# Staging the shifted input tile in a static arena buffer before the Pool engine's hi/lo split

A Trainium2 kernel in raw Bass, reviewed for correctness before it was run.

## The reference

~~~python
import numpy as np
import jax
import jax.numpy as jnp
def _softmax(x, axis=-1):
    return jax.nn.softmax(x, axis=axis)
def _gelu(x):
    return jax.nn.gelu(x, approximate=True)
def _silu(x):
    return jax.nn.silu(x)
def _sigmoid(x):
    return jax.nn.sigmoid(x)
def _layernorm(x, axis=-1, eps=1e-05):
    m = jnp.mean(x, axis=axis, keepdims=True)
    v = jnp.var(x, axis=axis, keepdims=True)
    return (x - m) / jnp.sqrt(v + eps)
def _scatter_add(tgt, idx, src, axis=0):
    return tgt.at[idx].add(src)
def _segment_sum(src, seg, n):
    return jax.ops.segment_sum(src, seg, n)
kernel_name = 'mk_macaron_d1_jaxref_r8_d94de5'
def setup_inputs(seed: int=0):
    np.random.seed(seed)
    _w = jnp.asarray
    def _L0_attn_setup():
        import jax, jax.numpy as jnp
        import numpy as np
        import math
        B, T, C = (2, 256, 128)
        NH = 16
        HD = C // NH
        def _rope_factor(T, d, dtype):
            theta = 1.0 / 10000.0 ** (2.0 * jnp.arange(0, d // 2, dtype=jnp.float32) / d)
            seq = jnp.arange(1, T + 1, dtype=jnp.float32)
            ang = jnp.einsum('n,d->nd', seq, theta)
            ang = jnp.concatenate([ang, ang], axis=-1)
            return (jnp.cos(ang) + jnp.sin(ang)).astype(dtype)
        key = jax.random.key(seed)
        ks = jax.random.split(key, 5)
        s = 0.02
        return {'x': jax.random.normal(ks[0], (B, T, C), dtype=jnp.float32), 'W_attn': jax.random.normal(ks[1], (3 * C, C), dtype=jnp.float32) * s, 'b_attn': jax.random.normal(ks[2], (3 * C,), dtype=jnp.float32) * s, 'W_proj': jax.random.normal(ks[3], (C, C), dtype=jnp.float32) * s, 'b_proj': jax.random.normal(ks[4], (C,), dtype=jnp.float32) * s}
    _L0_attn_in = _L0_attn_setup()
    def _L0_ffn_setup():
        import jax, jax.numpy as jnp
        import numpy as np
        DIM = 128
        DEPTH = 2
        HEADS = 8
        DIM_HEAD = 64
        WINDOW = 64
        INNER = HEADS * DIM_HEAD
        HID = int(DIM * 4 * 2 / 3)
        B, N = (2, 1024)
        QK_SCALE = 8.0
        def shift_token(t):
            t1, t2 = jnp.split(t, 2, axis=-1)
            t2 = jnp.pad(t2, ((0, 0), (1, 0), (0, 0)))[:, :-1]
            return jnp.concatenate([t1, t2], axis=-1)
        def l2norm(t):
            return t / jnp.clip(jnp.linalg.norm(t, axis=-1, keepdims=True), 1e-12)
        def rotate_half(x):
            x1, x2 = jnp.split(x, 2, axis=-1)
            return jnp.concatenate([-x2, x1], axis=-1)
        def rotary_xpos(q, k):
            n = q.shape[-2]
            half_idx = jnp.arange(0, DIM_HEAD, 2, dtype=jnp.float32)
            inv_freq = 1.0 / 10000.0 ** (half_idx / DIM_HEAD)
            t = jnp.arange(n, dtype=jnp.float32)
            freqs = t[:, None] * inv_freq[None, :]
            freqs = jnp.concatenate([freqs, freqs], axis=-1)
            base = (half_idx + 0.4 * DIM_HEAD) / (1.4 * DIM_HEAD)
            power = (t - n // 2) / float(WINDOW // 2)
            scale = base[None, :] ** power[:, None]
            scale = jnp.concatenate([scale, scale], axis=-1)
            cos, sin = (jnp.cos(freqs), jnp.sin(freqs))
            q = q * cos * scale + rotate_half(q) * sin * scale
            k = k * cos / scale + rotate_half(k) * sin / scale
            return (q, k)
        def local_attention(q, k, v):
            b, h, n, d = q.shape
            w = n // WINDOW
            bq = q.reshape(b, h, w, WINDOW, d) * QK_SCALE
            bk = k.reshape(b, h, w, WINDOW, d)
            bv = v.reshape(b, h, w, WINDOW, d)
            def look_around(t):
                p = jnp.pad(t, ((0, 0), (0, 0), (1, 0), (0, 0), (0, 0)))
                return jnp.concatenate([p[:, :, :w], p[:, :, 1:]], axis=3)
            bk, bv = (look_around(bk), look_around(bv))
            bt = jnp.arange(n).reshape(w, WINDOW)
            btp = jnp.pad(bt, ((1, 0), (0, 0)), constant_values=-1)
            btk = jnp.concatenate([btp[:w], btp[1:]], axis=1)
            sim = jnp.einsum('bhwid,bhwjd->bhwij', bq, bk)
            i = bt[:, :, None]
            j = btk[:, None, :]
            mask = (i < j) | (i > j + WINDOW) | (j == -1)
            sim = jnp.where(mask, -jnp.finfo(sim.dtype).max, sim)
            attn = jax.nn.softmax(sim, axis=-1)
            out = jnp.einsum('bhwij,bhwjd->bhwid', attn, bv)
            return out.reshape(b, h, n, d)
        def _layer(x, wqkv, qs, ksc, wo, lg, lb, w1, b1, w2, b2):
            b, n, _ = x.shape
            h = shift_token(x)
            qkv = h @ wqkv
            q, k, v = jnp.split(qkv, 3, axis=-1)
            to_heads = lambda t: t.reshape(b, n, HEADS, DIM_HEAD).transpose(0, 2, 1, 3)
            q, k, v = (to_heads(q), to_heads(k), to_heads(v))
            q = l2norm(q) * qs
            k = l2norm(k) * ksc
            q, k = rotary_xpos(q, k)
            o = local_attention(q, k, v)
            o = o.transpose(0, 2, 1, 3).reshape(b, n, INNER)
            x = x + o @ wo
            h = shift_token(x)
            mu = h.mean(-1, keepdims=True)
            var = h.var(-1, keepdims=True)
            h = (h - mu) / jnp.sqrt(var + 1e-05) * lg + lb
            h = h @ w1 + b1
            a, g = jnp.split(h, 2, axis=-1)
            h = a * jax.nn.gelu(g, approximate=False)
            x = x + h @ w2 + b2
            return x
        key = jax.random.key(seed)
        ks = jax.random.split(key, 6)
        return {'x': jax.random.normal(ks[0], (B, N, DIM), jnp.float32), 'wqkv': jax.random.normal(ks[1], (DEPTH, DIM, 3 * INNER), jnp.float32) * 0.02, 'q_scale': jnp.ones((DEPTH, DIM_HEAD), jnp.float32), 'k_scale': jnp.ones((DEPTH, DIM_HEAD), jnp.float32), 'wo': jax.random.normal(ks[2], (DEPTH, INNER, DIM), jnp.float32) * 0.02, 'ln_g': jnp.ones((DEPTH, DIM), jnp.float32), 'ln_b': jnp.zeros((DEPTH, DIM), jnp.float32), 'w1': jax.random.normal(ks[3], (DEPTH, DIM, 2 * HID), jnp.float32) * 0.02, 'b1': jnp.zeros((DEPTH, 2 * HID), jnp.float32), 'w2': jax.random.normal(ks[4], (DEPTH, HID, DIM), jnp.float32) * 0.02, 'b2': jnp.zeros((DEPTH, DIM), jnp.float32)}
    _L0_ffn_in = _L0_ffn_setup()
    _d = {'L0_attn_x': _L0_attn_in['x'], 'L0_attn_W_attn': _L0_attn_in['W_attn'], 'L0_attn_b_attn': _L0_attn_in['b_attn'], 'L0_attn_W_proj': _L0_attn_in['W_proj'], 'L0_attn_b_proj': _L0_attn_in['b_proj'], 'L0_ffn_wqkv': _L0_ffn_in['wqkv'], 'L0_ffn_q_scale': _L0_ffn_in['q_scale'], 'L0_ffn_k_scale': _L0_ffn_in['k_scale'], 'L0_ffn_wo': _L0_ffn_in['wo'], 'L0_ffn_ln_g': _L0_ffn_in['ln_g'], 'L0_ffn_ln_b': _L0_ffn_in['ln_b'], 'L0_ffn_w1': _L0_ffn_in['w1'], 'L0_ffn_b1': _L0_ffn_in['b1'], 'L0_ffn_w2': _L0_ffn_in['w2'], 'L0_ffn_b2': _L0_ffn_in['b2']}
    _x0 = _d['L0_attn_x']
    _d['L0_attn_x'] = jax.random.normal(jax.random.fold_in(jax.random.key(seed), 1), (4, 512, 128), dtype=_x0.dtype)
    del _x0
    return _d
def reference(L0_attn_x, L0_attn_W_attn, L0_attn_b_attn, L0_attn_W_proj, L0_attn_b_proj, L0_ffn_wqkv, L0_ffn_q_scale, L0_ffn_k_scale, L0_ffn_wo, L0_ffn_ln_g, L0_ffn_ln_b, L0_ffn_w1, L0_ffn_b1, L0_ffn_w2, L0_ffn_b2):
    def _L0_attn_ref(x, W_attn, b_attn, W_proj, b_proj):
        import jax, jax.numpy as jnp
        import numpy as np
        import math
        B, T, C = (2, 256, 128)
        NH = 16
        HD = C // NH
        def _rope_factor(T, d, dtype):
            theta = 1.0 / 10000.0 ** (2.0 * jnp.arange(0, d // 2, dtype=jnp.float32) / d)
            seq = jnp.arange(1, T + 1, dtype=jnp.float32)
            ang = jnp.einsum('n,d->nd', seq, theta)
            ang = jnp.concatenate([ang, ang], axis=-1)
            return (jnp.cos(ang) + jnp.sin(ang)).astype(dtype)
        Bs, Ts, Cs = x.shape
        qkv = x @ W_attn.T + b_attn
        q, k, v = jnp.split(qkv, 3, axis=-1)
        def to_heads(t):
            return t.reshape(Bs, Ts, NH, HD).transpose(0, 2, 1, 3)
        q, k, v = (to_heads(q), to_heads(k), to_heads(v))
        f = _rope_factor(Ts, HD, x.dtype)
        q = q * f
        k = k * f
        att = jnp.einsum('bhqd,bhkd->bhqk', q, k) * (1.0 / math.sqrt(HD))
        causal = jnp.tril(jnp.ones((Ts, Ts), dtype=bool))
        att = jnp.where(causal, att, jnp.finfo(att.dtype).min)
        att = jax.nn.softmax(att, axis=-1)
        y = jnp.einsum('bhqk,bhkd->bhqd', att, v)
        y = y.transpose(0, 2, 1, 3).reshape(Bs, Ts, Cs)
        y = y @ W_proj.T + b_proj
        return y
    def _L0_ffn_ref(x, wqkv, q_scale, k_scale, wo, ln_g, ln_b, w1, b1, w2, b2):
        import jax, jax.numpy as jnp
        import numpy as np
        DIM = 128
        DEPTH = 2
        HEADS = 8
        DIM_HEAD = 64
        WINDOW = 64
        INNER = HEADS * DIM_HEAD
        HID = int(DIM * 4 * 2 / 3)
        B, N = (2, 1024)
        QK_SCALE = 8.0
        def shift_token(t):
            t1, t2 = jnp.split(t, 2, axis=-1)
            t2 = jnp.pad(t2, ((0, 0), (1, 0), (0, 0)))[:, :-1]
            return jnp.concatenate([t1, t2], axis=-1)
        def l2norm(t):
            return t / jnp.clip(jnp.linalg.norm(t, axis=-1, keepdims=True), 1e-12)
        def rotate_half(x):
            x1, x2 = jnp.split(x, 2, axis=-1)
            return jnp.concatenate([-x2, x1], axis=-1)
        def rotary_xpos(q, k):
            n = q.shape[-2]
            half_idx = jnp.arange(0, DIM_HEAD, 2, dtype=jnp.float32)
            inv_freq = 1.0 / 10000.0 ** (half_idx / DIM_HEAD)
            t = jnp.arange(n, dtype=jnp.float32)
            freqs = t[:, None] * inv_freq[None, :]
            freqs = jnp.concatenate([freqs, freqs], axis=-1)
            base = (half_idx + 0.4 * DIM_HEAD) / (1.4 * DIM_HEAD)
            power = (t - n // 2) / float(WINDOW // 2)
            scale = base[None, :] ** power[:, None]
            scale = jnp.concatenate([scale, scale], axis=-1)
            cos, sin = (jnp.cos(freqs), jnp.sin(freqs))
            q = q * cos * scale + rotate_half(q) * sin * scale
            k = k * cos / scale + rotate_half(k) * sin / scale
            return (q, k)
        def local_attention(q, k, v):
            b, h, n, d = q.shape
            w = n // WINDOW
            bq = q.reshape(b, h, w, WINDOW, d) * QK_SCALE
            bk = k.reshape(b, h, w, WINDOW, d)
            bv = v.reshape(b, h, w, WINDOW, d)
            def look_around(t):
                p = jnp.pad(t, ((0, 0), (0, 0), (1, 0), (0, 0), (0, 0)))
                return jnp.concatenate([p[:, :, :w], p[:, :, 1:]], axis=3)
            bk, bv = (look_around(bk), look_around(bv))
            bt = jnp.arange(n).reshape(w, WINDOW)
            btp = jnp.pad(bt, ((1, 0), (0, 0)), constant_values=-1)
            btk = jnp.concatenate([btp[:w], btp[1:]], axis=1)
            sim = jnp.einsum('bhwid,bhwjd->bhwij', bq, bk)
            i = bt[:, :, None]
            j = btk[:, None, :]
            mask = (i < j) | (i > j + WINDOW) | (j == -1)
            sim = jnp.where(mask, -jnp.finfo(sim.dtype).max, sim)
            attn = jax.nn.softmax(sim, axis=-1)
            out = jnp.einsum('bhwij,bhwjd->bhwid', attn, bv)
            return out.reshape(b, h, n, d)
        def _layer(x, wqkv, qs, ksc, wo, lg, lb, w1, b1, w2, b2):
            b, n, _ = x.shape
            h = shift_token(x)
            qkv = h @ wqkv
            q, k, v = jnp.split(qkv, 3, axis=-1)
            to_heads = lambda t: t.reshape(b, n, HEADS, DIM_HEAD).transpose(0, 2, 1, 3)
            q, k, v = (to_heads(q), to_heads(k), to_heads(v))
            q = l2norm(q) * qs
            k = l2norm(k) * ksc
            q, k = rotary_xpos(q, k)
            o = local_attention(q, k, v)
            o = o.transpose(0, 2, 1, 3).reshape(b, n, INNER)
            x = x + o @ wo
            h = shift_token(x)
            mu = h.mean(-1, keepdims=True)
            var = h.var(-1, keepdims=True)
            h = (h - mu) / jnp.sqrt(var + 1e-05) * lg + lb
            h = h @ w1 + b1
            a, g = jnp.split(h, 2, axis=-1)
            h = a * jax.nn.gelu(g, approximate=False)
            x = x + h @ w2 + b2
            return x
        for l in range(DEPTH):
            x = _layer(x, wqkv[l], q_scale[l], k_scale[l], wo[l], ln_g[l], ln_b[l], w1[l], b1[l], w2[l], b2[l])
        return x
    x = L0_attn_x
    x = x + 0.5 * _L0_ffn_ref(_layernorm(x, axis=-1), L0_ffn_wqkv, L0_ffn_q_scale, L0_ffn_k_scale, L0_ffn_wo, L0_ffn_ln_g, L0_ffn_ln_b, L0_ffn_w1, L0_ffn_b1, L0_ffn_w2, L0_ffn_b2)
    x = x + _L0_attn_ref(_layernorm(x, axis=-1), L0_attn_W_attn, L0_attn_b_attn, L0_attn_W_proj, L0_attn_b_proj)
    x = x + 0.5 * _L0_ffn_ref(_layernorm(x, axis=-1), L0_ffn_wqkv, L0_ffn_q_scale, L0_ffn_k_scale, L0_ffn_wo, L0_ffn_ln_g, L0_ffn_ln_b, L0_ffn_w1, L0_ffn_b1, L0_ffn_w2, L0_ffn_b2)
    return x
_drawn_inputs = setup_inputs
def setup_inputs(seed=0):
    import zlib
    import numpy as np
    out = dict(_drawn_inputs(seed))
    spreads = {'L0_ffn_q_scale': (1.0, 0.6),
     'L0_ffn_k_scale': (1.0, 0.6),
     'L0_ffn_ln_g': (1.0, 0.6),
     'L0_ffn_ln_b': (0.0, 0.8),
     'L0_ffn_b1': (0.0, 0.8),
     'L0_ffn_b2': (0.0, 0.1)}
    factors = {'L0_attn_W_attn': 8.0,
     'L0_attn_b_attn': 8.0,
     'L0_attn_W_proj': 8.0,
     'L0_attn_b_proj': 12.327,
     'L0_ffn_wqkv': 3.174,
     'L0_ffn_wo': 3.167,
     'L0_ffn_w1': 5.295,
     'L0_ffn_w2': 5.209}
    for name, (base, spread) in spreads.items():
        noise = np.random.default_rng([zlib.crc32(name.encode()), seed]).standard_normal(out[name].shape)
        drawn = base * np.exp(spread * noise) if base else spread * noise
        out[name] = jnp.asarray(drawn.astype(out[name].dtype))
    for name, factor in factors.items():
        out[name] = (out[name] * factor).astype(out[name].dtype)
    return out
~~~

## The kernel before

This version passed the check below.

Parts that the change does not touch are left out, as marked.

~~~python
import math
import concourse.bass as bass
from concourse import mybir
from contextlib import ExitStack
import numpy as np
BATCH, SEQ, DIM = 4, 512, 128
HEADS, DH, WIN = 8, 64, 64
INNER = HEADS * DH
LAYERS = 2
HID = int(DIM * 4 * 2 / 3)
TILES = SEQ // 128
HB = [114, 114, HID - 228]
HO = [0, 114, 228]
NH, HD = 16, DIM // 16
BIG = -1e30
ARENA = 27216
C_ID, C_CEN, C_ONE, C_F = 0, 128, 256, 384
C_KEPT = C_F + 2 * SEQ
C_MF, C_MS, C_CS, C_CT = (C_KEPT + 128 * i for i in range(4))
C_COS = C_KEPT + 512
C_SIN = C_COS + 2 * SEQ // 2
C_ALL = C_SIN + 2 * SEQ // 2
V_B1, V_B2, V_G, V_B, V_Q, V_V, V_P, V_O = 0, 12, 14, 16, 18, 20, 21, 22
def b1_column(l, a, m):
    return V_B1 + 4 * m + 2 * l + a
def constants():
    c = np.zeros((128, C_ALL), np.float32)
    i = np.arange(128)
    c[:, C_ID:C_ID + 128] = np.eye(128)
    c[:, C_CEN:C_CEN + 128] = np.eye(128) - 1.0 / 128
    c[:, C_ONE:C_ONE + 128] = 1.0 / 128
    q, col = i[:64, None], i[None, :]
    first = np.where(col < 64, col <= q, col >= q + 64)
    second = (col >= q) & (col <= q + 64)
    start = first & (col < 64)
    c[:, C_MS:C_MS + 128] = np.where(np.concatenate([first, second]), 0, BIG)
    c[:, C_MF:C_MF + 128] = np.where(np.concatenate([start, second]), 0, BIG)
    c[:, C_CS:C_CS + 128] = np.where(i[None, :] <= i[:, None], 0, BIG)
    c[:, C_CT:C_CT + 128] = np.where(i[None, :] >= i[:, None], 0, BIG)
    half = np.arange(0, DH, 2, dtype=np.float32)
    inv = (np.float32(1.0) / np.float32(10000.0) ** (half / np.float32(DH))).astype(np.float32)
    t = np.arange(SEQ, dtype=np.float32)
    fr = (t[:, None] * inv[None, :]).astype(np.float32)
    fr = np.concatenate([fr, fr], -1).astype(np.float64)
    base = ((half + 0.4 * DH) / (1.4 * DH)).astype(np.float32).astype(np.float64)
    sc = base[None, :] ** ((t.astype(np.float64) - SEQ // 2) / float(WIN // 2))[:, None]
    sc = np.concatenate([sc, sc], -1)
    sign = np.where(np.arange(DH) < DH // 2, -1.0, 1.0)
    for h, (s, g) in enumerate(((sc, 8.0), (1 / sc, 1.0))):
        cos = np.cos(fr) * s * g * 256.0
        sin = np.sin(fr) * s * g * 256.0 * sign
        for j in range(TILES):
            o = j * 128 + h * DH
            c[:, C_COS + o:C_COS + o + DH] = cos[j * 128:(j + 1) * 128]
            c[:, C_SIN + o:C_SIN + o + DH] = sin[j * 128:(j + 1) * 128]
    th = (1.0 / 10000.0 ** (2.0 * np.arange(0, HD // 2, dtype=np.float32) / HD)).astype(np.float32)
    ang = (np.arange(1, SEQ + 1, dtype=np.float32)[:, None] * th[None, :]).astype(np.float32)
    ang = np.concatenate([ang, ang], -1).astype(np.float64)
    f = np.repeat((np.cos(ang) + np.sin(ang)).T, NH, axis=0)
    c[:, C_F:C_F + SEQ] = f / math.sqrt(HD)
    c[:, C_F + SEQ:C_KEPT] = f
    return c
def macaron(nc, x, W_attn, b_attn, W_proj, b_proj, wqkv, q_scale, k_scale, wo, ln_g, ln_b,
            w1, b1, w2, b2, cst, out):
    F, BF = mybir.dt.float32, mybir.dt.bfloat16
    FR = mybir.dt.float32r
    ALU, ACT, AX = mybir.AluOpType, mybir.ActivationFunctionType, mybir.AxisListType.X
    ctx = ExitStack()
    with ctx:
        def sb(name, shape, dt=F):
            return ctx.enter_context(nc.sbuf_tensor(name, shape, dt))
        def sem(name):
            return ctx.enter_context(nc.semaphore(name))
        PS = ctx.enter_context(nc.psum_tensor("PS", [128, 8, 512], F))
        qk_ps = PS[:, 0:2, :].rearrange("p a n -> p (a n)")
        v_ps = PS[:, 2, :]
        sc_ps = PS[:, 3:5, :].rearrange("p a n -> p (a n)")
        tr_ps = PS[:, 5:7, :].rearrange("p a n -> p (a n)")
        o_ps = PS[:, 7, :]
        C = sb("C", [128, C_KEPT])
        ident, centre, mean = C[:, 0:128], C[:, 128:256], C[:, 256:384]
        cb = sb("cb", [128, 5, 128], BF)
        identb, mask_start, mask_inner, mask_qk, mask_kq = (cb[:, i, :] for i in range(5))
        cc = sb("cc", [128, 2])
        xT = sb("xT", [128, BATCH, SEQ])
        yT = sb("yT", [128, BATCH, SEQ + 2])
        zT = sb("zT", [128, BATCH, SEQ + 2])
        wqkv_s = sb("wqkv_s", [128, LAYERS, 3 * INNER])
        wq_low = sb("wq_low", [128, LAYERS, 3 * INNER])
        h_in = sb("h_in", [128, 2, 2, 128])
        wo_s = sb("wo_s", [128, LAYERS, 4, DIM])
        w1_s = sb("w1_s", [128, LAYERS, 2 * HID])
        w2_s = sb("w2_s", [128, LAYERS, 3, DIM])
        vecs = sb("vecs", [128, 23])
        qks = sb("qks", [128, LAYERS, 2, DH])
        cosT = sb("cosT", [128, LAYERS, TILES, 2, DH])
        sinT = sb("sinT", [128, LAYERS, TILES, 2, DH])
        wqkT = sb("wqkT", [128, 3, DIM])
        wpT = sb("wpT", [128, DIM])
        hn = sb("hn", [128, SEQ])
        hc = sb("hc", [128, SEQ])
        nsq = sb("nsq", [128, BATCH, SEQ])
        rstd = sb("rstd", [128, BATCH, SEQ])
        arena = sb("arena", [128, ARENA])
        at = [0]
        def carve(*shape):
            n = int(np.prod(shape))
            v = arena[:, at[0]:at[0] + n]
            at[0] += n
            if len(shape) == 2:
                v = v.rearrange("p (a b) -> p a b", a=shape[0])
            if len(shape) == 3:
                v = v.rearrange("p (a b c) -> p a b c", a=shape[0], b=shape[1])
            if len(shape) == 4:
                v = v.rearrange("p (a b c d) -> p a b c d", a=shape[0], b=shape[1], c=shape[2])
            return v
        sq = carve(1024)
        nrm = carve(3, 16)
        rn = carve(16)
        qn = carve(1024)
        rs = carve(1024)
        rc = carve(1024)
        qr = carve(1024)
        qz = carve(HEADS, 128)
        kT = carve(2, 4, 128)
        v_s = carve(4, INNER)
        vm = carve(2, INNER)
        p_s = carve(2, HEADS, 128)
        nmax = carve(2, HEADS)
        den = carve(2, HEADS)
        rden = carve(2, HEADS)
        pT = carve(HEADS, 128)
        oT = carve(4, 128)
        u_s = carve(3, SEQ)
        layer_words = at[0]
        at[0] = 0
        V_SLOT = TILES * NH * (HD + 1) + 32
        stacks_1 = carve(2 * NH * SEQ // 2 + V_SLOT)
        pe_s = carve(6, 1280)
        mx = carve(4, 16)
        mres = carve(128)
        mpart = carve(3 * 64)
        osb = carve(SEQ)
        rec = carve(TILES, 4)
        ytok = carve(TILES, DIM)
        yaT = carve(SEQ)
        beyond = max(layer_words, at[0])
        at[0] = beyond
        stacks_0 = carve(2 * NH * SEQ // 2 + V_SLOT)
        assert at[0] <= ARENA
        def stack(k, i):
            n = NH * SEQ // 2
            return (stacks_0, stacks_1)[k][:, i * n:(i + 1) * n]
        def v_slot(k):
            return (stacks_0, stacks_1)[k][:, NH * SEQ:]
        def v_heads(k):
            return v_slot(k)[:, 0:TILES * NH * (HD + 1)].rearrange("p (t h d) -> p t h d", t=TILES, h=NH)
        qstb, kstb = ([stack(k, i).bitcast(BF).rearrange("p (h t) -> p h t", h=NH) for k in range(2)]
                      for i in range(2))
        qkf = rstd[:, 1:3, :]
        partb = nsq[:, 1:4, :].bitcast(BF).rearrange("p i (c t) -> p i c t", c=2)
        mpartb = mpart.bitcast(BF).rearrange("p (i t) -> p i t", i=3)
        xin = arena[:, 0:2048].rearrange("p (n f) -> p n f", f=DIM)
        otok = arena[:, beyond:beyond + BATCH * SEQ].rearrange("p (b n) -> p b n", b=BATCH)
        rows = arena[0:22, beyond + 512:beyond + 640]
        wq_in = arena[:, beyond + 3584:beyond + 6656].rearrange("p (l n) -> p l n", l=LAYERS)
        wa = arena[:, beyond:beyond + 512].rearrange("p (n f) -> p n f", f=DIM)
        CS = arena[:, beyond + 1024:beyond + 1024 + C_ALL - C_KEPT]
        scr = nc.dram_tensor("scr", (3, 2, 128, SEQ), BF, kind="Internal").ap()
        scrm = nc.dram_tensor("scrm", (3, NH, TILES, 128), BF, kind="Internal").ap()
        x_loaded = sem("x_loaded")
        first_loaded = sem("first_loaded")
        rest_loaded = sem("rest_loaded")
        rows_loaded = sem("rows_loaded")
        rows_zero = sem("rows_zero")
        vecs_ps = sem("vecs_ps")
        vecs_done = sem("vecs_done")
        masks_done = sem("masks_done")
        xt_ps = sem("xt_ps")
        scaled = sem("scaled")
        tables_done = sem("tables_done")
        folded = sem("folded")
        w_ps = sem("w_ps")
        w_done = sem("w_done")
        bias_ps = sem("bias_ps")
        eps_set = sem("eps_set")
        zeroed = sem("zeroed")
        hi_done = sem("hi_done")
        h_ready = sem("h_ready")
        w_hi = sem("w_hi")
        w_split = sem("w_split")
        w_again = sem("w_again")
        qkv_done = sem("qkv_done")
        sq_done = sem("sq_done")
        v_ready = sem("v_ready")
        ss_done = sem("ss_done")
        ssc_done = sem("ssc_done")
        lnq_done = sem("lnq_done")
        r_done = sem("r_done")
        qn_done = sem("qn_done")
        rots_done = sem("rots_done")
        rotc_done = sem("rotc_done")
        qr_done = sem("qr_done")
        kr_done = sem("kr_done")
        qktr_done = sem("qktr_done")
        qzhi_done = sem("qzhi_done")
        qzlo_done = sem("qzlo_done")
        kt_done = sem("kt_done")
        sc_done = sem("sc_done")
        max_done = sem("max_done")
        exp_done = sem("exp_done")
        rden_done = sem("rden_done")
        pn_done = sem("pn_done")
        pttr_done = sem("pttr_done")
        pta_done = sem("pta_done")
        ptd_done = sem("ptd_done")
        pv_done = sem("pv_done")
        oev_done = sem("oev_done")
        wo_done = sem("wo_done")
        z_done = sem("z_done")
        vm_done = sem("vm_done")
        cen_done = sem("cen_done")
        hc_done = sem("hc_done")
        csq_done = sem("csq_done")
        var_done = sem("var_done")
        lnr_done = sem("lnr_done")
        rstd_done = sem("rstd_done")
        hn_done = sem("hn_done")
        g_done = sem("g_done")
        gl_done = sem("gl_done")
        a_done = sem("a_done")
        u_done = sem("u_done")
        w2_done = sem("w2_done")
        y_ready = sem("y_ready")
        x_ready = sem("x_ready")
        out_ps = sem("out_ps")
        out_sb = sem("out_sb")
        stored = sem("stored")
        stack_rows = sem("stack_rows")
        m_qk = sem("m_qk")
        m_v = sem("m_v")
        m_vp = sem("m_vp")
        m_f = sem("m_f")
        m_p1 = sem("m_p1")
        m_r1 = sem("m_r1")
        m_p2 = sem("m_p2")
        m_p3 = sem("m_p3")
        m_sav = sem("m_sav")
        m_stk = sem("m_stk")
        m_s = sem("m_s")
        m_max = sem("m_max")
        m_t = sem("m_t")
        m_m1 = sem("m_m1")
        m_m2 = sem("m_m2")
        m_m3 = sem("m_m3")
        m_m4 = sem("m_m4")
        m_msav = sem("m_msav")
        m_st = sem("m_st")
        m_exp = sem("m_exp")
        m_pv = sem("m_pv")
        m_osb = sem("m_osb")
        m_ot = sem("m_ot")
        m_rec = sem("m_rec")
        m_yt = sem("m_yt")
        m_ytt = sem("m_ytt")
        m_ya = sem("m_ya")
        m_pr = sem("m_pr")
        m_hc = sem("m_hc")
        max_stacked = [sem(f"max_stacked{g}") for g in range(4)]
        def y_count(L, b):
            return (L + L // 2) * 4 + b + 1
        def y_after(L, b):
            return (L + 1 + L // 2) * 4 + b + 1
        def tile(L, b, j, back):
            while j < back:
                if isinstance(b, int) and b == 0:
                    if L % 2 == 0:
                        return None
                    L, b = L - 1, BATCH
                b, back = b - 1, back - 4
            return L, b, j - back
        def stages(L, b, j, live):
            return [(L, b, j) if live else None] + [tile(L, b, j, k) if live or j < k else None
                                                   for k in range(1, 5)]
        def late(t, n):
            return not isinstance(t[1], int) or num(t) >= n
        def num(t):
            L, b, j = t
            return 16 * L + 4 * b + j
        def norm_index(L, b):
            if L == 1 and isinstance(b, int) and b == BATCH - 1:
                return 12
            return (4 + 4 * L + b) if L < 2 else (SECOND_NORM + 4 + 4 * (L - 2) + b)
        def mid_norm(n):
            return 12 + n if n else 11
        SECOND_NORM = 16
        CENTRE_BANK, VARIANCE_BANK = (3, 4, 5, 6), (0, 1, 2, 7)
        PAIRS, LAG = 8 * BATCH, 4
        def slots(r):
            work = [None, None, None]
            if r % 2 == 0:
                if 1 <= r // 2 <= 4 * BATCH:
                    work[0] = ("max", r // 2 - 1)
                if r >= LAG + 2:
                    work[1:] = [("pv", (r - LAG - 2) // 2), ("o", (r - LAG - 2) // 2)]
            else:
                b = r // 8
                if r % 8 == 1 and b + 1 < BATCH:
                    work = [("centre", b + 1), ("variance", b + 1), ("q", b + 1)]
                if r % 8 == 3 and b + 1 < BATCH:
                    work = [("k", b + 1), None, None]
                if r % 8 == 5 and b >= 1:
                    work = [("y", b - 1), ("project", b - 1), None]
                if r % 8 == 7 and b + 1 < BATCH:
                    work = [("v", b + 1), None, None]
            return work
        ROUNDS = PAIRS + LAG
        TAIL = [("pv", 4 * BATCH - 1), ("o", 4 * BATCH - 1), ("y", BATCH - 1), ("project", BATCH - 1)]
        USES = [w for r in range(ROUNDS) for w in slots(r) if w is not None] + TAIL
        def bank_of(what, n):
            early = {"centre": 0, "variance": 1, "q": 0, "k": 1, "v": 2}
            return PS[:, early[what] if n == 0 and what in early else 7, :]
        def freed(what, n):
            return {"centre": (m_hc, n + 1), "variance": (lnr_done, mid_norm(n) + 1),
                    "q": (m_f, 2 * n + 1), "k": (m_f, 2 * n + 2), "v": (m_vp, n + 1),
                    "max": (m_m2, n + 1), "pv": (m_osb, n + 1), "o": (m_yt, n + 1),
                    "y": (m_ya, n + 1), "project": (x_ready, 4 + n + 1)}[what]
        def s_units(n):
            h = 2 * (n % 8)
            return [[(0, h, 3)], [(0, h, 2), (384, h, 0)], [(0, h + 1, 3)],
                    [(0, h + 1, 2), (384, h + 1, 0)], [(0, h, 1), (256, h + 1, 1)]]
        def st_units(n):
            h = 2 * (n % 8)
# ... lines 334 to 413 left out
        def _(pe):
            mm, tr = nc.tensor.matmul, nc.tensor.transpose
            def q_product(t):
                (L, b, j), n = t, num(t)
                pe.wait_ge(h_ready, n + 1)
                if isinstance(b, int) and n in (0, 16, 32):
                    pe.wait_ge(w_split, n // 16 + 1)
# ... lines 421 to 424 left out
            def split_product(out, L, j, c):
                hi, lo = (h_in[:, j % 2, i, :].bitcast(FR) for i in range(2))
                w_hi, w_lo = (w[:, L % 2, 512 * c:512 * c + 512].bitcast(FR) for w in (wqkv_s, wq_low))
                mm(out, hi, w_hi, start=True, stop=False)
                mm(out, hi, w_lo, start=False, stop=False)
                return mm(out, lo, w_hi, start=False, stop=True)
            def kv_products(t):
                L, b, j = t
# ... lines 433 to 733 left out
        def _(act):
            A = nc.scalar.activation
# ... lines 736 to 772 left out
            def k_evict(t):
                n = num(t)
                act.wait_ge(qktr_done, n + 1)
                if late(t, 1):
                    act.wait_ge(sc_done, n)
                A(kT[:, t[2] % 2, :, :], tr_ps[:, 512:1024].rearrange("p (h n) -> p h n", h=4),
# ... lines 779 to 954 left out
        def _(dve):
            V = nc.vector
# ... lines 957 to 971 left out
            def normalise(t):
                n, k = num(t), t[2] % 2
                dve.wait_ge(r_done, n + 1)
                if late(t, 1):
                    dve.wait_ge(rots_done, n)
                    dve.wait_ge(rotc_done, n)
# ... lines 978 to 981 left out
            def rotate(t):
# ... lines 983 to 985 left out
                if isinstance(b, int) and n in (0, 16):
                    dve.wait_ge(tables_done, L + 1)
                if late(t, 1):
                    dve.wait_ge(qr_done, n)
                    dve.wait_ge(kr_done, n)
# ... lines 991 to 994 left out
            def rotated_rest(t):
                n, k = num(t), t[2] % 2
                dve.wait_ge(rotc_done, n + 1)
                dve.wait_ge(rots_done, n + 1)
                if late(t, 1):
                    dve.wait_ge(qktr_done, n)
                V.tensor_tensor(qr[:, 256:1024], rc[:, 256:1024], rs[:, 256:1024],
# ... lines 1002 to 1031 left out
            def residual(t):
                (L, b, j), n = t, num(t)
                dve.wait_ge(wo_done, n + 1)
                lo, up = slice(128 * j, 128 * j + 128), slice(128 * j + 1, 128 * j + 129)
                V.tensor_tensor(zT[0:64, b, lo], o_ps[0:64, 0:128], yT[0:64, b, lo], ALU.add)
                V.tensor_tensor(zT[64:128, b, up], o_ps[64:128, 0:128], yT[64:128, b, up],
                                ALU.add).then_inc(z_done, 1)
# ... lines 1039 to 1061 left out
            def block_norm(q, b):
# ... lines 1063 to 1067 left out
                dve.wait_ge(hn_done, q + 1)
                V.engine_nop().then_inc(y_ready, 1)
            def tables(l):
                for j in range(TILES):
# ... lines 1072 to 1078 left out
            def split_w(l):
                V.tensor_copy(wqkv_s[:, l, :].bitcast(FR), wq_in[:, l, :]).then_inc(w_hi, 1)
                dve.wait_ge(w_hi, l + 1)
                V.tensor_tensor(wq_low[:, l, :].bitcast(FR), wq_in[:, l, :], wqkv_s[:, l, :],
                                ALU.subtract).then_inc(w_split, 1)
            def masks():
                V.tensor_copy(cb[:, 0, :], ident)
# ... lines 1086 to 1125 left out
                    pt_evict(t3)
                if t4 is not None and not mlp_due:
                    residual(t4)
                if t2 is not None:
                    copy_v(t2)
                if t2 is not None:
                    reciprocal(t2)
                if t1 is not None:
                    q_lower(t1)
                if mlp_due:
                    mlp_norm(t4)
                if t0 is not None:
                    sum_squares(t0)
                if t0 is not None:
                    normalise(t0)
                if mlp_due:
                    mlp(t4)
            def add_half(b, k):
                dve.wait_ge(y_ready, y_after(2 * k + 1, b))
                V.scalar_tensor_tensor(xT[0:64, b, :], yT[0:64, b, 0:SEQ], 0.5, xT[0:64, b, :],
                                       ALU.mult, ALU.add)
                V.scalar_tensor_tensor(xT[64:128, b, :], yT[64:128, b, 1:SEQ + 1], 0.5, xT[64:128, b, :],
                                       ALU.mult, ALU.add).then_inc(x_ready, 1)
            def slot(what, n):
                bank, g = bank_of(what, n), n % 4
                if what == "variance":
                    q = mid_norm(n)
                    dve.wait_ge(rstd_done, q + 1)
                    if n:
                        dve.wait_ge(m_v, n)
                    V.tensor_tensor(hn[:, :], hc[:, :], rstd[:, 0, :], ALU.mult).then_inc(hn_done, 1)
                if what in ("q", "k"):
                    c = 0 if what == "q" else 1
                    dve.wait_ge(m_qk, 2 * n + c + 1)
                    if n:
                        dve.wait_ge(m_p3, n)
                    V.scalar_tensor_tensor(qkf[:, c, :], bank, vecs[:, V_Q + c:V_Q + c + 1],
                                           C[:, C_F + c * SEQ:C_F + (c + 1) * SEQ], ALU.add,
                                           ALU.mult).then_inc(m_f, 1)
                if what == "max":
                    t = bank[0:16, 0:128]
                    dve.wait_ge(m_t, n + 1)
                    if n:
                        dve.wait_ge(m_msav, 16 * n)
                    V.tensor_scalar(mpartb[0:16, 0, :], t, -1.0, None, ALU.mult).then_inc(m_m1, 1)
                    dve.wait_ge(m_m1, n + 1)
                    V.scalar_tensor_tensor(mres[0:16, :], t, -1.0, mpartb[0:16, 0, :], ALU.mult,
                                           ALU.subtract).then_inc(m_m2, 1)
                    dve.wait_ge(m_m2, n + 1)
                    V.tensor_copy(mpartb[0:16, 1, :], mres[0:16, :]).then_inc(m_m3, 1)
                    dve.wait_ge(m_m3, n + 1)
                    V.tensor_tensor(mpartb[0:16, 2, :], mres[0:16, :], mpartb[0:16, 1, :],
                                    ALU.subtract).then_inc(m_m4, 1)
                if what == "o":
                    dve.wait_ge(m_ot, n + 1)
                    o = bank.rearrange("p (q j e) -> p q j e", q=TILES, j=4)
                    r4 = rec.rearrange("p q (j o) -> p q j o", o=1)
                    if n:
                        dve.wait_ge(m_yt, n)
                    V.reciprocal(r4, o[:, :, :, HD:HD + 1]).then_inc(m_rec, 1)
                    dve.wait_ge(m_rec, n + 1)
                    if g == 0 and n:
                        dve.wait_ge(m_ytt, n // 4)
                    V.tensor_tensor(ytok[:, :, 32 * g:32 * g + 32].rearrange("p q (j e) -> p q j e", j=4),
                                    o[:, :, :, 0:HD], r4.broadcast_to((128, TILES, 4, HD)),
                                    ALU.mult).then_inc(m_yt, 1)
                if what == "project":
                    dve.wait_ge(m_pr, n + 1)
                    V.scalar_tensor_tensor(xT[:, n, :], bank, vecs[:, V_O:V_O + 1], xT[:, n, :],
                                           ALU.add, ALU.add).then_inc(x_ready, 1)
            def max_unit(n, i):
                u, g, c = 5 * n + i, n // 2 % 4, 8 * (n % 2)
                bank, m = PS[:, 5 + u % 2, :], mx[:, g, :]
                dve.wait_ge(m_s, u + 1)
                if i == 0 and n >= 8:
                    dve.wait_ge(m_t, n // 2 - 3)
                if i in (0, 2):
                    o = c + 4 * (i // 2) + 3
                    last = V.reduce_max(m[:, o:o + 1], bank, AX)
                elif i in (1, 3):
                    o = c + 4 * (i // 2)
                    V.reduce_max(m[:, o + 2:o + 3], bank[:, 0:384], AX)
                    last = V.reduce_max(m[:, o:o + 1], bank[:, 384:512], AX)
                else:
                    last = V.reduce_max(m[:, c + 1:c + 6:4], bank.rearrange("p (a n) -> p a n", a=2), AX)
                last.then_inc(m_max, 1)
            def drain(block_no, j):
                if j == 0:
                    for b in range(3):
                        add_half(b, block_no)
                if block_no == 0 and j == 3:
                    for what in ("variance", "q", "k"):
                        slot(what, 0)
                    dve.wait_ge(m_v, 1)
            def layers(block_no):
                for L in (2 * block_no, 2 * block_no + 1):
                    for j in range(4):
                        step(L, 0, j)
                        if L == 0 and j == 1:
                            weights()
                    if L == 0:
                        tables(1)
                        dve.wait_ge(rest_loaded, 16 * len(load_rest))
                        split_w(1)
                    with dve.Fori(1, BATCH) as b:
                        for j in range(4):
                            step(L, b, j)
                for j in range(4):
                    drain(block_no, j)
                    step(L, BATCH, j, live=False)
            V.memset(rows[:, :], 0.0).then_inc(rows_zero, 1)
            V.memset(cc[:, 0:1], 1e-5)
            for b in range(BATCH):
                V.memset(yT[64:128, b, 0:1], 0.0)
                last = V.memset(zT[64:128, b, 0:1], 0.0)
            last.then_inc(eps_set, 1)
            for b in range(BATCH):
                dve.wait_ge(xt_ps, b + 1)
                V.tensor_copy(xT[:, b, :], PS[:, VARIANCE_BANK[b], :]).then_inc(x_ready, 1)
            dve.wait_ge(first_loaded, 16 * len(load_first))
            split_w(0)
            block_norm(0, 0)
            layers(0)
            add_half(3, 0)
            for r in range(ROUNDS):
                work = slots(r)
                for i in range(5):
                    if r < PAIRS:
                        max_unit(r, i)
                    if i < 3 and work[i] is not None and work[i][0] != "o":
                        slot(*work[i])
                if work[2] is not None and work[2][0] == "o":
                    slot(*work[2])
            slot(*TAIL[1])
            slot(*TAIL[3])
            block_norm(SECOND_NORM, 0)
            layers(1)
            add_half(3, 1)
        @block.gpsimd
        def _(pool):
            P = nc.gpsimd
            def shifted_input(t):
                (L, b, j), n = t, num(t)
                hi, lo, y = h_in[:, j % 2, 0, :], h_in[:, j % 2, 1, :], yT[:, b, 128 * j:128 * j + 128]
                pool.wait_ge(y_ready, y_count(L, b))
                if late(t, 2):
                    pool.wait_ge(qkv_done, n - 1)
                P.tensor_copy(hi.bitcast(FR), y).then_inc(hi_done, 1)
                pool.wait_ge(hi_done, n + 1)
                P.engine_nop()
                P.tensor_tensor(lo.bitcast(FR), y, hi, ALU.subtract).then_inc(h_ready, 1)
            def sine_part(t):
                (L, b, j), n = t, num(t)
                k = j % 2
                pool.wait_ge(qn_done, n + 1)
                if isinstance(b, int) and n in (0, 16):
                    pool.wait_ge(tables_done, L + 1)
                if late(t, 1):
                    pool.wait_ge(qr_done, n)
                    pool.wait_ge(kr_done, n)
                for c in (1, 0):
                    src = qn[:, 512 * c:512 * c + 512]
                    base = src.offset
                    swapped = bass.AP(src.tensor, base + 32, [list(src.ap[0]), [64, HEADS], [-32, 2], [1, 32]])
                    last = P.tensor_tensor(
                        rs[:, 512 * c:512 * c + 512].rearrange("p (h a d) -> p h a d", h=HEADS, a=2),
                        swapped,
                        sinT[:, L % 2, j, c, :].rearrange("p (o a d) -> p o a d", o=1, a=2)
                        .broadcast_to((128, HEADS, 2, 32)), ALU.mult)
                last.then_inc(rots_done, 1)
            def rotated_q(t):
                n, k = num(t), t[2] % 2
                pool.wait_ge(rotc_done, n + 1)
                pool.wait_ge(rots_done, n + 1)
                if late(t, 1):
                    pool.wait_ge(qktr_done, n)
                P.tensor_tensor(qr[:, 0:256], rc[:, 0:256], rs[:, 0:256],
                                ALU.add).then_inc(qr_done, 1)
            def normalise(t):
                n, k = num(t), t[2] % 2
                pool.wait_ge(rden_done, n + 1)
                P.tensor_tensor(p_s[:, k, :, :], p_s[:, k, :, :],
                                rden[:, k, :].rearrange("p (h o) -> p h o", o=1).broadcast_to((128, HEADS, 128)),
                                ALU.mult).then_inc(pn_done, 1)
            def step(L, b, j, live=True):
                t0, t1, t2, t3, t4 = stages(L, b, j, live)
                if t0 is not None:
                    shifted_input(t0)
                if t1 is not None:
                    sine_part(t1)
                    rotated_q(t1)
                if t2 is not None:
                    normalise(t2)
            def set_slot(k):
                P.memset(stack(k, 0)[64:96, :], 0.0)
                P.memset(kstb[k][64:96, :, :], 1.0).then_inc(stack_rows, 1)
                pool.wait_ge(stack_rows, k + 1)
                P.memset(v_slot(k)[:, TILES * NH * (HD + 1):], 0.0)
                P.memset(v_heads(k)[:, :, :, HD:HD + 1], 1.0).then_inc(zeroed, 1)
            def zero_layers():
                P.memset(qz, 0.0)
                P.memset(kT, 0.0)
                P.memset(v_s[:, 3, :], 0.0).then_inc(zeroed, 1)
            def drain(block_no, j):
                if block_no == 0 and j == 0:
                    pool.wait_ge(pn_done, 16 * 2 - 2)
                    pool.wait_ge(qkv_done, 16 * 2)
                    set_slot(0)
            def layers(block_no):
                for L in (2 * block_no, 2 * block_no + 1):
                    for j in range(4):
                        step(L, 0, j)
                    with pool.Fori(1, BATCH) as b:
                        for j in range(4):
                            step(L, b, j)
                for j in range(4):
                    drain(block_no, j)
                    step(L, BATCH, j, live=False)
            pool.wait_ge(rows_zero, 1)
            with nc.allow_non_contiguous_dma("256 biases, reordered"):
                for dst, src in load_rows:
                    pool.dma_start(dst, src).then_inc(rows_loaded, 16)
            zero_layers()
            layers(0)
            def parts(b):
                pool.wait_ge(m_p1, b + 1)
                P.tensor_tensor(qkf, qkf, partb[:, 0, :, :], ALU.subtract).then_inc(m_r1, 1)
                pool.wait_ge(m_p2, b + 1)
                P.tensor_tensor(partb[:, 2, :, :], qkf, partb[:, 1, :, :], ALU.subtract).then_inc(m_p3, 1)
            parts(0)
            pool.wait_ge(x_ready, 8)
            pool.wait_ge(m_p3, 1)
            set_slot(1)
            for b in range(1, BATCH):
                parts(b)
            pool.wait_ge(w_again, 16 * LAYERS)
            P.tensor_tensor(wq_low[:, :, :].bitcast(FR), wq_in, wqkv_s[:, :, :], ALU.subtract).then_inc(w_split, 1)
            pool.wait_ge(m_pv, 4 * BATCH)
            zero_layers()
            layers(1)
_INS = ['L0_attn_x', 'L0_attn_W_attn', 'L0_attn_b_attn', 'L0_attn_W_proj', 'L0_attn_b_proj',
        'L0_ffn_wqkv', 'L0_ffn_q_scale', 'L0_ffn_k_scale', 'L0_ffn_wo', 'L0_ffn_ln_g', 'L0_ffn_ln_b',
        'L0_ffn_w1', 'L0_ffn_b1', 'L0_ffn_w2', 'L0_ffn_b2']
def kernel(**inputs):
    import numpy as _np
    import concourse.bacc as _bacc
    from concourse import mybir as _mybir
    from concourse.bass_utils import run_bass_kernel_spmd as _run
    nc = _bacc.Bacc("TRN2", target_bir_lowering=False, num_devices=1)
    arrays, args = {}, []
    for name in _INS:
        a = _np.ascontiguousarray(inputs[name])
        arrays[f"in_{name}_dram"] = a
        args.append(nc.dram_tensor(f"in_{name}_dram", a.shape, _mybir.dt.from_np(a.dtype), kind="ExternalInput").ap())
    c = constants()
    arrays["constants_dram"] = c
    args.append(nc.dram_tensor("constants_dram", c.shape, _mybir.dt.float32, kind="ExternalInput").ap())
    args.append(nc.dram_tensor("out_0_dram", (BATCH, SEQ, DIM), _mybir.dt.float32, kind="ExternalOutput").ap())
    macaron(nc, *args)
    r = _run(nc, [arrays], core_ids=[0])
    return r.results[0]["out_0_dram"]
~~~

## The change

The Pool engine splits each 128-token tile of `yT` into a rounded part `hi` and a remainder `lo` for the compensated fp32r QKV product. The new code first copies the tile, whose address depends on the loop register, into a fixed buffer `h_tile` at the front of the arena, and subtracts from that copy. A new semaphore `h_copied` orders the copy before the subtraction. The existing `h_ready` guards reuse of the single buffer, and the spacer `engine_nop` is dropped.

~~~diff
--- before.py
+++ after.py
@@ -113,8 +113,9 @@
                 v = v.rearrange("p (a b c) -> p a b c", a=shape[0], b=shape[1])
             if len(shape) == 4:
                 v = v.rearrange("p (a b c d) -> p a b c d", a=shape[0], b=shape[1], c=shape[2])
             return v
+        h_tile = carve(128)
         sq = carve(1024)
         nrm = carve(3, 16)
         rn = carve(16)
         qn = carve(1024)
@@ -184,8 +185,9 @@
         w_done = sem("w_done")
         bias_ps = sem("bias_ps")
         eps_set = sem("eps_set")
         zeroed = sem("zeroed")
+        h_copied = sem("h_copied")
         hi_done = sem("hi_done")
         h_ready = sem("h_ready")
         w_hi = sem("w_hi")
         w_split = sem("w_split")
@@ -1267,14 +1269,17 @@
             def shifted_input(t):
                 (L, b, j), n = t, num(t)
                 hi, lo, y = h_in[:, j % 2, 0, :], h_in[:, j % 2, 1, :], yT[:, b, 128 * j:128 * j + 128]
                 pool.wait_ge(y_ready, y_count(L, b))
+                if late(t, 1):
+                    pool.wait_ge(h_ready, n)
+                P.tensor_copy(h_tile, y).then_inc(h_copied, 1)
                 if late(t, 2):
                     pool.wait_ge(qkv_done, n - 1)
                 P.tensor_copy(hi.bitcast(FR), y).then_inc(hi_done, 1)
+                pool.wait_ge(h_copied, n + 1)
                 pool.wait_ge(hi_done, n + 1)
-                P.engine_nop()
-                P.tensor_tensor(lo.bitcast(FR), y, hi, ALU.subtract).then_inc(h_ready, 1)
+                P.tensor_tensor(lo.bitcast(FR), h_tile, hi, ALU.subtract).then_inc(h_ready, 1)
             def sine_part(t):
                 (L, b, j), n = t, num(t)
                 k = j % 2
                 pool.wait_ge(qn_done, n + 1)
~~~

## The check

The check is the build for the chip, then a run in the instruction-level simulator with its race detector on. The run must end, and the outputs must be finite and agree with the reference within bounds. The ways it can end:

A. it passes
B. a data race: two accesses to the same memory (SBUF, PSUM or DRAM) that nothing orders, a PSUM bank conflict among them
C. a semaphore race: a wait that different increments can meet, or an increment or clear that is not ordered with a wait and can change what the wait sees
D. deadlock or hang: instructions wait on each other for ever, whether the build finds the cycle, the simulator stops, or the run times out
E. NaN or inf turns up in an output or on the way
F. wrong values: finite, but they differ from the reference by more than the check allows
G. a read of memory that was never written or still holds another tile's data, or an access out of bounds
H. the build refuses the kernel: no space, an operand or instruction that the hardware rules do not allow, or a check of the builder such as low-precision accumulation
I. the chip stops the program with an error

## The review, before the run

**Arena aliasing (the riskiest part).** `h_tile = carve(128)` takes words 0:128 and moves every layer buffer up by 128.
- Layer words were 15472 and are now 15600.
- The attention carve is 8800 (`stacks_1`) + 7680 (`pe_s`) + 64 + 128 + 192 + 512 + 16 + 512 + 512 = 18416.
- So `beyond = max(layer_words, at[0])` stays 18416, and `stacks_0` ends at 27216, exactly `ARENA`. The assert holds, and `otok`, `rows`, `wq_in`, `wa` and `CS` do not move.
- The shifted `u_s` ends at 15600, inside `pe_s` (8800:16480). It does not reach `mx`, `mres`, `mpart`, `osb` or `ytok`, so layer data meets no new attention buffer beyond `stacks_1` and `pe_s`, which it already shared.

**`h_tile` against `xin` (arena 0:2048).** The first Pool write waits for `y_ready` 1. DVE gives that in `block_norm(0, 0)`, after its loop has waited on `xt_ps` 1 to 4. The transposes that read `xin` are therefore finished, and the load precedes them.

**`h_tile` against `stacks_1`, entering attention.** The last use in `layers(0)` is n=31, which ends in `h_ready` 32. PE needs that for its last product, and the batch-3 residual and `x_ready` 8 follow from it. Pool waits `x_ready` 8 before `set_slot(1)`. The DMA fills of `stacks_1` are out of sight. They already had to follow uses of `sq`, which occupied the same words and was written only after the product that needs `h_ready`.

**`h_tile` against `stacks_1`, entering `layers(1)`.** Pool passes `m_pv` 16 before `zero_layers()` and the n=32 copy. PE's score products on `stacks_1` come before its last PV product in program order. The shifted `v_s[:, 3, :]` (8896:9408) now lies wholly in `pe_s[0]`, whose last reader is also covered by `m_pv` 16.

**RAW on `h_tile` and `hi`.** The subtraction follows `wait_ge(h_copied, n + 1)` and `wait_ge(hi_done, n + 1)`. Each semaphore gains one per tile, so tile n brings it to n+1. These are real completion waits, which the Trainium skill's GPSIMD reference asks for between dependent Pool instructions. The removed `engine_nop` ordered nothing that these waits do not order.

**WAR on `h_tile`.** There is one buffer for all j. `if late(t, 1): pool.wait_ge(h_ready, n)` makes tile n wait for subtractions 0 to n-1. Only n=0 skips it. In the `Fori` bodies b is not an int, so `late` is true and the wait is always emitted. At n=32 it asks for 32, all supplied by `layers(0)`.

**WAR on `h_in`.** The `qkv_done` n-1 wait still stands before the `hi` copy, and `lo` follows it. The two parities of j are unchanged.

**WAR on `yT`.** Both readers of `y` are now copies. Both complete before `h_ready` rises, because the subtraction waits for both. The later rewrite of `yT` hangs off the QKV chain, as before.

**Deadlock.** The new waits are on Pool's own earlier instructions. The staging copy sits before the `qkv_done` wait, and the change puts no new wait on PE in front of it. No cycle appears.

**Semaphores.** There are about 103 in the visible list against the 256 on the core, of which some are reserved. `h_copied` has a single incrementer, and no visible line clears it.

**Build.** `h_tile` is a plain [128, 128] fp32 view. The dynamic operand is used in two `tensor_copy` calls, a form already present for `hi`. Several waits before one instruction already occur in `rotated_q`.

**Numerics.** An fp32-to-fp32 copy is exact, so `h_tile - hi` equals `y - hi`. The `hi` rounding and the `FR` outputs are unchanged. All 128 columns of `h_tile` are written before they are read.

The least trust belongs to arena words 0:128, shared by `xin`, `h_tile` and `stacks_1`, because the DMA side of `stacks_1` is not visible.

A 93%, B 3%, C 0.5%, D 1%, E 0.3%, F 0.7%, G 0.5%, H 0.8%, I 0.2%

Forecast: A.

## The result

The version passed the check.

## An earlier try

An earlier version of this change failed with a data race:

~~~text
RaceCondition: Single-core race (core 0)
WRITE(arena) without proper synchronization with prior op READ(arena) which is Pool instruction #21, but this WRITE is only synchronized with Pool instructions through #19.
Prior Instruction I-9601 :  PL TensorTensor wait:S[hi_done]>=1 out=[dt.float32r@h_in_set+128:[[512, 128], [1, 128]]] in=[dt.float32@arena_set:[[27216, 128], [1, 128]], dt.float32@h_in_set:[[512, 128], [1, 128]]] op=AluOpType.subtract  update:S[h_ready]++1
Current Instruction I-9603 :  PL TensorCopy wait:S[y_ready]>=1 out=[dt.float32@arena_set:[[27216, 128], [1, 128]]] in=[dt.float32@yT_set+128:[[2056, 128], [1, 128]]]  update:S[h_copied]++1
~~~

From that version to this one:

~~~diff
--- before.py
+++ after.py
@@ -1264,23 +1264,25 @@
             layers(1)
             add_half(3, 1)
         @block.gpsimd
         def _(pool):
             P = nc.gpsimd
             def shifted_input(t):
                 (L, b, j), n = t, num(t)
                 hi, lo, y = h_in[:, j % 2, 0, :], h_in[:, j % 2, 1, :], yT[:, b, 128 * j:128 * j + 128]
                 pool.wait_ge(y_ready, y_count(L, b))
+                if late(t, 1):
+                    pool.wait_ge(h_ready, n)
+                P.tensor_copy(h_tile, y).then_inc(h_copied, 1)
                 if late(t, 2):
                     pool.wait_ge(qkv_done, n - 1)
-                P.tensor_copy(h_tile, y).then_inc(h_copied, 1)
+                P.tensor_copy(hi.bitcast(FR), y).then_inc(hi_done, 1)
                 pool.wait_ge(h_copied, n + 1)
-                P.tensor_copy(hi.bitcast(FR), h_tile).then_inc(hi_done, 1)
                 pool.wait_ge(hi_done, n + 1)
                 P.tensor_tensor(lo.bitcast(FR), h_tile, hi, ALU.subtract).then_inc(h_ready, 1)
             def sine_part(t):
                 (L, b, j), n = t, num(t)
                 k = j % 2
                 pool.wait_ge(qn_done, n + 1)
                 if isinstance(b, int) and n in (0, 16):
                     pool.wait_ge(tables_done, L + 1)
                 if late(t, 1):
~~~

## Which parts matter

Each of these was run through the same check:

- the change without its part at lines 1271 to 1271 (from `if late(t, 2):`) of the kernel before: deadlocked ("DeadlockException: Deadlock detected! / simulate(): machine quiescent with 12 timeline(s) still parked — deadlock: /   core 0 I-233: parked on SemWait { wait: SyncWait { sync_type: semaphore, id: 119, ant_name: Some("h_ready"), wait_mode: sem_ge_imm, wait_value: Some(1), wait_reg: None }, receive_overhead_ns: 12 }")
- the change without its part at lines 1274 to 1276 (from `pool.wait_ge(hi_done, n + 1)`) of the kernel before: passed the check

## Why

**Reuse of `h_tile` from tile to tile.** There is one 128-word buffer for every j, so the copy for tile n overwrites what the subtraction for tile n-1 reads. The lines that order them are `if late(t, 1):` and `pool.wait_ge(h_ready, n)`. `h_ready` rises once per tile, on the subtraction itself, so value n means that subtractions 0 to n-1 are complete. The earlier try shows the slip. It lacked this wait, and the detector named a subtraction reading arena words 0:128 after `hi_done` 1 (tile 0) and a copy writing those words from `yT_set+128` (tile 1, j=1).

At tile 1 `late(t, 2)` is false, so neither try waits on `qkv_done` there. For later tiles, `qkv_done` n-1 reaches back only to the product of tile n-2, and so does not itself cover subtraction n-1. That does not show the earlier try open at every later tile: from tile 2 on, except at tile 33, Pool has already passed the `rots_done` wait in `rotated_q`, which a Pool instruction after subtraction n-1 raises, while tiles 1 and 33 have no such wait between subtraction n-1 and the copy. Only the tile 0 and tile 1 pair was reported. It also read `hi` from `h_tile` and copied after the `qkv_done` wait. Neither difference could have ordered the named pair.

**From copy to subtraction.** `pool.wait_ge(h_copied, n + 1)` and `pool.wait_ge(hi_done, n + 1)` stand before the subtraction, and each semaphore gains one per tile. With the inserted copy and the reuse wait removed together and the `h_copied` wait kept, the kernel deadlocked. In code order, Pool makes the `hi` copy and then reaches the `h_copied` wait, which nothing raises. The subtraction that raises `h_ready` comes after that wait. PE's `pe.wait_ge(h_ready, n + 1)` for tile 0 needs 1, which matches the reported `wait_value: Some(1)`. So PE waits for Pool, and Pool waits for an increment that has been removed. In the diff the copy is the only source of `h_copied`, and this run agrees. It does not test the reuse wait by itself.

**What the staging buys.** With the old ending restored (no `h_copied` wait, the nop and a subtraction from `y`), the kernel also passed, and `h_tile` was then written and never read. Staging through `h_tile` is therefore not needed for this check. The full version passes without the nop, so that form does not need it. Whether the original form needs it was not run.

**The moved arena.** The layer buffers grow from 15472 to 15600 words, and the attention side takes 18416. `beyond` is the larger of the two and stays at 18416. `stacks_0` still ends at 27216, which equals `ARENA`. Everything at a fixed offset from `beyond` stays put. Had the layer side been the larger, 128 more words would have tripped `assert at[0] <= ARENA`, because no word is spare.

**Words 0:128 over the whole kernel.** `xin` comes first; its transposes are waited on through `xt_ps` before `block_norm(0, 0)` raises `y_ready`. Next comes `h_tile`, then `stacks_1`, then `h_tile` again after `pool.wait_ge(m_pv, 4 * BATCH)`. The waits on the transfers into `stacks_1` are in lines left out. That nothing collides there rests on the passing run.

**Numbers.** An fp32 copy into an fp32 tile changes no value, so `h_tile - hi` equals `y - hi`.

**Not settled.** Dropping the `h_copied` wait alone was not run. The race message counts Pool instructions "through #19", which suggests that a wait on a later Pool instruction covers earlier ones. If so, `hi_done` might already cover the copy. That is an inference only. Reading `hi` from `y` rather than from `h_tile` was not isolated either.

## On a chip

The pass does not show what the extra Pool copy costs in time, nor how real Pool cores overlap consecutive instructions. The Trainium skill's GPSIMD reference says the eight cores are not held together between instructions. Here each core reads back only its own partitions, and completion waits stand in between, so nothing shown points to a fault on the chip.

## The review in hindsight

The forecast was right. The deciding step was the one under "WAR on `h_tile`": "makes tile n wait for subtractions 0 to n-1". That is the ordering whose absence made the earlier try race. The arena count, with `stacks_0` ending exactly at 27216, also holds when recomputed.

One step claims more than its source. The review says completion waits are what the GPSIMD reference "asks for between dependent Pool instructions". That page asks for them where a different core wrote the partitions being read. Copy and subtraction here work on the same 128 partitions, so each core reads its own output. The waits are sound, but that rule does not require them for this pair.

The remark that the nop "ordered nothing that these waits do not order" agrees with the pass. No run tested the nop by itself.

## What to carry to other kernels

When a staging buffer is put in front of an existing step, count its slots and find the wait that holds the next write until the last reader is done, even when writer and reader are on the same engine. A wait inherited from a double-buffered neighbour reaches back two tiles and does not by itself protect a single buffer. When an increment is removed, check that no wait on it is left: here the wait without its increment stopped the kernel at the first tile.
